# A change to a kernel

A Trainium2 kernel in raw Bass. Each change is traced through the code before it is run; then its result is given, and at the end why.

## The inputs

The reference program's inputs, by name, type and shape:

~~~text
x: float32 [625, 256]
src: int32 [20000]
dst: int32 [20000]
L0_gnn_W_l: float32 [256, 256]
L0_gnn_W_r: float32 [256, 256]
L0_gnn_b_r: float32 [256]
L0_mix_Wqkv: float32 [768, 256]
L0_mix_bqkv: float32 [768]
L0_mix_Wproj: float32 [256, 256]
L0_mix_bproj: float32 [256]
L0_mix_temperature: float32 [1, 8, 1, 1]
L0_ffn_W1: float32 [256, 1024]
L0_ffn_b1: float32 [1024]
L0_ffn_Wg: float32 [1024, 8]
L0_ffn_bg: float32 [8]
L0_ffn_Wd: float32 [8, 1024, 256]
L0_ffn_bd: float32 [8, 256]
~~~

## The kernel

This version passes the check below. Parts that the changes do not touch are left out, as marked.

~~~python
from contextlib import ExitStack
import concourse.bass as bass
from concourse import mybir
F32 = mybir.dt.float32
F16 = mybir.dt.float16
BF16 = mybir.dt.bfloat16
I32 = mybir.dt.int32
U32 = mybir.dt.uint32
ALU = mybir.AluOpType
ACT = mybir.ActivationFunctionType
AX = mybir.AxisListType
P = 128
LN_EPS = 1e-5
NORM_EPS = 1e-12
def gps_layer(nc, x, edges, w_qkv, b_qk, b_v, w_lr, b_r, w_proj, b_proj, temp,
              w1, b1, wg, bg, wd, bd, rows_sorted, out):
    N, C = out.shape
    TP = 125
    T = N // TP
    KC = C // P
    NCH = edges.shape[2]
    GC = 5
    NG = NCH // GC
    OHB = 7
    OHW = TP * (T - 1) + P
    H = temp.shape[1]
    D = C // H
    HG = P // D
    SC2 = float(D) ** 0.5
    SC = SC2 ** 0.5
    HID = w1.shape[2]
    KH = HID // P
    E = bg.shape[1]
    HALF = [(0, (N + 1) // 2), ((N + 1) // 2, N)]
    HW = HALF[0][1]
    BANK = 512
    SPLIT = [(0, BANK), (BANK, N)]
    EB = 4
    EVEN = 112
    assert (T + E - 1) % EB == 0 and EB <= T
    assert N == T * TP and NG * GC == NCH and H == 2 * HG
    with ExitStack() as ctx:
        def sb(name, shape, dt=F32):
            return ctx.enter_context(nc.sbuf_tensor(name, shape, dt))
        def sem(name):
            return ctx.enter_context(nc.semaphore(name))
        ps = ctx.enter_context(nc.psum_tensor("ps", [P, 8, BANK], F32))
        psf = ps[:, :, :].rearrange("p b n -> p (b n)")
        x_all = sb("x_all", [P, T, C])
        x_sb = x_all[0:TP]
        edges_sb = sb("edges_sb", [P, 2, NCH], I32)
        src_i, dst_i = edges_sb[0:TP, 0], edges_sb[0:TP, 1]
# ... lines 53 to 68 left out
        WD = E * KH * C
        OH = OHB * 2 * GC * OHW // 2
        BIG = 2 * KH * N
        assert OH + 6 * N <= WD + BIG and T * (N + 1) <= WD
        mem = sb("mem", [P, WD + BIG])
        wd_sb = mem[:, 0:WD].rearrange("p (e k c) -> p e k c", e=E, k=KH)
        big = mem[:, WD:WD + BIG]
        bd_sb = sb("bd_sb", [E, C])
        ident = sb("ident", [P, P])
# ... lines 78 to 80 left out
        ones_c = sb("ones_c", [P, P])
# ... lines 82 to 100 left out
        QB = P + 1
# ... lines 102 to 106 left out
        hT = big[:, 0:KH * N].rearrange("p (k n) -> p k n", k=KH)
        hT_step = big[:, KH * N:KH * N + EB * KH * TP].rearrange("p (b k n) -> p b k n", b=EB, k=KH)
# ... lines 109 to 112 left out
        RW = C + rows_sorted.shape[1]
        row = sb("row", [TP, T, RW])
        RK = rows_sorted.shape[1]
        x2n = row[:, :, 0:C]
        kept = row[:, :, C:C + RK]
        x2 = kept[:, :, 0:C]
        selp = kept[:, :, C:C + E]
# ... lines 120 to 132 left out
        MA = sb("MA", [P, 2, P])
        ks = sb("ks", [P, 2])
        vs = sb("vs", [P, 2])
        NGB = 4
# ... lines 137 to 140 left out
        PW = N + N % 2
        lgT = yT_sb[:, 0:N]
        selT = yT_sb[0:E, N:2 * N]
        perm = at_sb[0:TP, 0:T * PW // 2].bitcast(BF16).rearrange("p (t n) -> p t n", t=T)
        xs = qk_sb[0:TP, 0:3 * T * C // 2].bitcast(BF16).rearrange("p (i t c) -> p i t c", i=3, t=T)
        A = at_sb[0:TP, :].rearrange("p (t n) -> p t n", t=T)
        AT = big[0:TP, 0:T * N].rearrange("p (s n) -> p s n", s=T)
# ... lines 148 to 153 left out
        se = sb("se", [TP, T])
        eq = sb("eq", [TP, T, E])
        rk = sb("rk", [TP, T])
        tri = sb("tri", [TP, TP])
        tot = sb("tot", [TP, E, T])
# ... lines 159 to 163 left out
        STEPS = T + E - 1
# ... lines 165 to 171 left out
        stair = sb("stair", [1, 4, STEPS], I32)
# ... lines 173 to 181 left out
        in_bd = sem("in_bd")
# ... lines 183 to 242 left out
        x2_ready = sem("x2_ready")
        f_ps = sem("f_ps")
        h_ready = sem("h_ready")
        lg_ps = sem("lg_ps")
        ex_in = sem("ex_in")
        ex_ready = sem("ex_ready")
        rank_in = sem("rank_in")
        rank_ps = sem("rank_ps")
        pos_ready = sem("pos_ready")
        rows_sent = sem("rows_sent")
        rows_back = sem("rows_back")
        stair_ready = sem("stair_ready")
        hT_staged = sem("hT_staged")
        selT_ps = sem("selT_ps")
        selT_ready = sem("selT_ready")
        bd_ps = sem("bd_ps")
        acc_ready = sem("acc_ready")
        e_ps = sem("e_ps")
        out_sent = sem("out_sent")
        AW = TP + 1
        TW = (T - 1) * TP
        def a_last(t):
            return ps[:, 5 + t // 4, P * (t % 4):P * (t % 4) + AW]
        def sum_parts():
            for t in range(T):
                yield cum[:, t, 0:TW + 1], ps[0:TP, t, 0:TW + 1]
            yield cum[:, 0:4, TW + 1:N + 1], ps[0:TP, 5, :].rearrange("p (t n) -> p t n", n=P)[:, :, 1:AW]
            yield cum[:, 4, TW + 1:N + 1], ps[0:TP, 6, 1:AW]
        def at_block(s, t):
            return ps[0:TP, s, TP * t:TP * (t + 1)] if t < 4 else ps[0:TP, 5 + s // 4, TP * (s % 4):TP * (s % 4 + 1)]
        def at_parts():
            for s in range(T):
                yield AT[:, s, 0:TW], ps[0:TP, s, 0:TW]
            yield AT[:, 0:4, TW:N], ps[0:TP, 5, 0:TW].rearrange("p (s n) -> p s n", n=TP)
            yield AT[:, 4, TW:N], ps[0:TP, 6, 0:TP]
        def act_steps(g):
            return 5 if g == 0 else 4 if g % 3 == 1 else 3
        QKV_BANKS = (7, 4, 5, 6)
        JOB_M = 0
        JOB_QKT = JOB_M + 1
        JOB_U = JOB_QKT + T
        JOB_N = JOB_U + 4
        JOBS = JOB_N + 4
        FIRST = 3
        halves = [(hg, hf) for hg in range(2) for hf in range(2)]
        def groups_past(job):
            return [g for g in (OHB + 2 * job - 1, OHB + 2 * job) if OHB <= g < NG]
        def x_bank(j):
            return ps[:, 4 + j, :]
        def wide(b):
            return psf[:, BANK * b:BANK * b + T * P].rearrange("p (t n) -> p t n", n=P)[:, :, 0:TP]
        def x2T_bank(t):
            return ps[:, 4 + t % 4, 0:KC * TP].rearrange("p (c n) -> p c n", c=KC)
        RP_BANKS = ((0, 7), (2, 1))
        def tiles(row):
            return row.rearrange("p (t n) -> p t n", n=TP)
        units = [(hg, hf, m, pr) for hg in range(2) for hf in range(2) for m in range(T) for pr in range(2)]
        SLOTS = 3
        block = ctx.enter_context(nc.Block())
        @block.sync
        def _(sp):
            sp.dma_start(edges_sb[:, :, :], edges).then_inc(in_e, 16)
            sp.wait_ge(in_x, 16)
            sp.dma_start(wqkv_sb[:, :, :], w_qkv).then_inc(in_wqkv, 16)
            sp.dma_start(bqk_all[:, :], b_qk.partition_broadcast(P)).then_inc(in_bqk, 16)
            sp.dma_start(wlr_sb[:, :, :], w_lr).then_inc(in_wlr, 16)
            sp.dma_start(br_all[:, :], b_r.partition_broadcast(P)).then_inc(in_bias, 16)
            sp.dma_start(bproj_all[:, :], b_proj.partition_broadcast(P)).then_inc(in_bias, 16)
            sp.dma_start(temp_all[:, :], temp.partition_broadcast(P)).then_inc(in_bias, 16)
            sp.dma_start(bv_sb[:, :], b_v).then_inc(in_bv, 16)
            sp.dma_start(wproj_sb[:, :, :], w_proj).then_inc(in_wproj, 16)
            sp.dma_start(w1_sb[:, :, :], w1).then_inc(in_w1, 16)
            sp.dma_start(b1_sb[:, :], b1).then_inc(in_gate, 16)
            sp.wait_ge(wg_zero, 1)
            sp.dma_start(wg_sb[:, :, 0:E], wg).then_inc(in_gate, 16)
            sp.dma_start(bg_all[:, :], bg.partition_broadcast(P)).then_inc(in_gate, 16)
            sp.dma_start(bd_sb[:, :], bd).then_inc(in_bd, 16)
            sp.wait_ge(A_ready, T)
            for e in range(E):
                sp.dma_start(wd_sb[:, e, :, :], wd[:, e, :, :]).then_inc(in_wd, 16)
            sp.wait_ge(rows_sent, 16 * T)
            by_row = rows_sorted.rearrange("(t p) c -> p t c", p=TP)
            sp.dma_start(kept[0:EVEN], by_row[0:EVEN]).then_inc(rows_back, 16)
            sp.dma_start(kept[EVEN:TP], by_row[EVEN:TP]).then_inc(rows_back, 16)
        @block.gpsimd
        def _(pool):
            made = [0]
            def step(ins):
                made[0] += 1
                ins.then_inc(pool_chain, 1)
                pool.wait_ge(pool_chain, made[0])
            nc.gpsimd.memset(zeros[:, :], 0.0).then_inc(zeros_ready, 1)
            step(nc.gpsimd.iota(node_ids[:, :], pattern=[[1, OHW]], base=0, channel_multiplier=0,
                                allow_small_or_imprecise_dtypes=True))
            step(nc.gpsimd.iota(ids_m1[:, :], pattern=[[1, OHW]], base=-1, channel_multiplier=0,
                                allow_small_or_imprecise_dtypes=True))
            nc.gpsimd.iota(thr[:, :], pattern=[[TP, T + 1]], base=0, channel_multiplier=0,
                           allow_small_or_imprecise_dtypes=True).then_inc(ids_ready, 1)
            step(nc.gpsimd.memset(ident[:, :], 0.0))
            nc.gpsimd.affine_select(out=ident[:, :], in_=ident[:, :], compare_op=ALU.not_equal, fill=1.0,
                                    base=0, pattern=[[-1, P]], channel_multiplier=1).then_inc(ident_ready, 1)
            step(nc.gpsimd.memset(ones_c[:, :], 1.0))
            nc.gpsimd.iota(erank[:, :], pattern=[[-1, E]], base=E, channel_multiplier=0,
                           allow_small_or_imprecise_dtypes=True).then_inc(ranks_ready, 1)
            step(nc.gpsimd.memset(base_col[:, :], 2.0 * N * SC2 * SC2))
            step(nc.gpsimd.memset(qk[:, :, 2:4, P:QB], 1.0))
            step(nc.gpsimd.iota(step_m[:, :], pattern=[[1, STEPS]], base=-E, channel_multiplier=0,
                                allow_small_or_imprecise_dtypes=True))
            b4 = blk[:, :].rearrange("p (j d) -> p j d", d=D)
            step(nc.gpsimd.memset(blk[:, :], 1.0))
            step(nc.gpsimd.affine_select(out=b4, in_=b4, compare_op=ALU.is_ge, fill=0.0,
                                         base=0, pattern=[[-D, HG], [0, D]], channel_multiplier=1))
            step(nc.gpsimd.affine_select(out=b4, in_=b4, compare_op=ALU.is_ge, fill=0.0,
                                         base=D - 1, pattern=[[D, HG], [0, D]], channel_multiplier=-1))
            step(nc.gpsimd.memset(tri[:, :], 1.0))
            step(nc.gpsimd.affine_select(out=tri[:, :], in_=tri[:, :], compare_op=ALU.is_gt, fill=0.0,
                                         base=0, pattern=[[1, TP]], channel_multiplier=-1))
            nc.gpsimd.memset(z[:, :, C:C + 1], 1.0).then_inc(consts_ready, 1)
            pool.wait_ge(A_done, 1)
            pool.wait_ge(in_bias, 48)
            step(nc.gpsimd.tensor_tensor(br_sb[:, :], br_sb[:, :], bproj_sb[:, :], ALU.add))
            for t in range(T):
                ins = nc.gpsimd.tensor_tensor(xb[:, t, :], x_sb[:, t, :], br_sb[:, :], ALU.add)
            ins.then_inc(xb_ready, 1)
            nc.gpsimd.iota(node, pattern=[[TP, T]], base=0, channel_multiplier=1,
                           allow_small_or_imprecise_dtypes=True).then_inc(node_ready, 1)
            pool.wait_ge(node_ready, 1)
            pool.wait_ge(pos_ready, 1)
            for t in range(T):
                nc.gpsimd.indirect_dma_start(rows_sorted, bass.IndirectOffsetOnAxis(pos[:, t:t + 1], 0),
                                             kept[:, t, :], None).then_inc(rows_sent, 16)
            for t in range(T):
                pool.wait_ge(acc_ready, T + E + t)
                nc.gpsimd.indirect_dma_start(out, bass.IndirectOffsetOnAxis(node_u[:, t:t + 1], 0),
                                             x2[:, t, :], None).then_inc(out_sent, 16)
            pool.wait_ge(out_sent, 16 * T)
        @block.scalar
        def _(act):
            act.dma_start(x_all[:, :, :], x).then_inc(in_x, 16)
            act.wait_ge(root_ready, 1)
            nc.scalar.activation(root[:, :], root[:, :], ACT.Sqrt)
            def step_rows(g, first, last):
                for j in range(first, last):
                    ins = nc.scalar.activation(oh[:, g % OHB, 0, j, :], ids_m1[:, :], ACT.Sign,
                                               bias=half_src[:, g * GC + j:g * GC + j + 1])
                return ins
            def fill(g):
                if g >= OHB:
                    act.wait_ge(oh_free, g - OHB + 1)
                step_rows(g, 0, act_steps(g)).then_inc(steps_ready, 1)
            def fill_past(job):
                for g in groups_past(job):
                    fill(g)
            def square(t):
                act.wait_ge(qk_ready, t + 1)
                nc.scalar.activation(sq[:, t, :].rearrange("p (b c) -> p b c", b=4), qk[:, t, :, 0:P], ACT.Square
                                     ).then_inc(sq_ready, 1)
            act.wait_ge(ids_ready, 1)
            act.wait_ge(half_ready, 1)
            step_rows(0, 0, 3)
            act.wait_ge(var_ready, 1)
            nc.scalar.activation(rstd[:, :], rstd[:, :], ACT.Sqrt).then_inc(std_ready, 1)
            step_rows(0, 3, act_steps(0)).then_inc(steps_ready, 1)
            for j in range(3):
                own = slice(2 * TP * j, min(2 * TP * (j + 1), N))
                act.wait_ge(xT_ps, j + 1)
                nc.scalar.copy(xnT[:, :, own], x_bank(j)[:, 0:KC * (own.stop - own.start)].rearrange(
                    "p (c n) -> p c n", c=KC)).then_inc(xT_copied, 1)
# ... lines 411 to 413 left out
            for t in range(T):
                act.wait_ge(qkv_ps, T + t + 1)
                nc.scalar.copy(vz[:, t, 0:2 * C], ps[0:TP, QKV_BANKS[(T + t) % 4], :]).then_inc(vz_ready, 1)
                if t == 0:
                    act.wait_ge(sums_ready, 1)
                    nc.scalar.activation(nrm[:, :, 0, :], nrm[:, :, 0, :], ACT.Sqrt, scale=SC2)
                    nc.scalar.activation(nrm[:, :, 1, :], nrm[:, :, 1, :], ACT.Sqrt).then_inc(std_ready, 1)
# ... lines 421 to 423 left out
            for j in range(T):
                act.wait_ge(b7_full, JOB_QKT + j + 1)
                nc.scalar.copy(qkT[:, 4 * TP * j:4 * TP * (j + 1)], ps[:, 7, 0:4 * TP]).then_inc(b7_free, 1)
                fill_past(JOB_QKT + j)
            for j in range(4):
                fill_past(JOB_U + j)
            act.wait_ge(consts_ready, 1)
            for j, (hg, hf) in enumerate(halves):
                lo, hi = HALF[hf]
                act.wait_ge(b7_full, JOB_N + j + 1)
                nc.scalar.activation(rn[:, hg, lo:hi], ps[:, 7, 0:hi - lo], ACT.Identity, bias=base_col[:, :]
                                     ).then_inc(b7_free, 1)
                fill_past(JOB_N + j)
            act.wait_ge(A_done, 1)
            for n, (sums, banks) in enumerate(sum_parts()):
                if n % 2 == 0:
                    nc.scalar.copy(sums, banks).then_inc(A_copied_a, 1)
            for u, (hg, hf, m, pr) in enumerate(units):
                lo, hi = HALF[hf]
                w = hi - lo
                act.wait_ge(s_ps, u // 2 + 1)
                if u >= NGB:
                    act.wait_ge(g_used, (u - NGB) // 2 + 1)
                b = 2 * (u % SLOTS)
                nc.scalar.activation(gsq[:, u % NGB, :, 0:w], ps[0:TP, b:b + 2, 0:w], ACT.Square,
                                     bias=sc2_col[0:TP, :]).then_inc(g_ready, 1)
            for t in range(T):
                act.wait_ge(var2_ready, t + 1)
                nc.scalar.activation(rstd[:, t:t + 1], rstd[:, t:t + 1], ACT.Sqrt).then_inc(std2_ready, 1)
            for t in range(T):
                act.wait_ge(x2T_ps, t + 1)
                nc.scalar.copy(x2nT[:, :, TP * t:TP * (t + 1)], x2T_bank(t)).then_inc(x2T_ready, 1)
            act.wait_ge(in_gate, 48)
            def hidden(again):
                for k in range(KH):
                    act.wait_ge(f_ps, again * KH + k + 1)
                    nc.scalar.activation(hT[:, k, :], psf[:, 1024 * (k % 2):1024 * (k % 2) + N], ACT.Gelu,
                                         bias=b1_sb[:, k:k + 1]).then_inc(h_ready, 1)
            hidden(0)
            act.wait_ge(ex_in, 1)
            nc.scalar.activation(ex[:, :, :], lg[:, :, :], ACT.Exp).then_inc(ex_ready, 1)
            for c in range(KC):
                act.wait_ge(xsT_ps, c + 1)
                nc.scalar.copy(x2nT[:, c, :], psf[:, 1024 * c:1024 * c + N]).then_inc(xsT_ready, 1)
            hidden(1)
            act.wait_ge(stair_ready, 1)
            act.wait_ge(h_ready, 2 * KH)
            with act.Fori(0, STEPS // EB) as i:
                for b in range(EB):
                    first = act.value_load(stair[0:1, 1, bass.ds(i * EB + b, 1)], max_val=(T - 1) * TP)
                    act.wait_ge(e_ps, i * EB + (b + 1))
                    nc.scalar.copy(hT_step[:, b, :, :], hT[:, :, bass.ds(first, TP)]).then_inc(hT_staged, 1)
        @block.vector
        def _(dve):
            made = [0]
            def step(ins):
                made[0] += 1
                ins.then_inc(dve_chain, 1)
                dve.wait_ge(dve_chain, made[0])
            nc.vector.memset(root[:, :], 1.0).then_inc(root_ready, 1)
            step(nc.vector.memset(sc2_col[:, :], SC2))
            nc.vector.memset(wg_sb[:, :, :], 0.0).then_inc(wg_zero, 1)
            dve.wait_ge(in_e, 16)
            nc.vector.tensor_copy(src_f[:, :], src_i[:, :])
            step(nc.vector.tensor_copy(dst_f[:, :], dst_i[:, :]))
            nc.vector.tensor_scalar(half_src[:, :], src_f[:, :], -1.0, 0.5, ALU.mult, ALU.add).then_inc(half_ready, 1)
            dve.wait_ge(in_x, 16)
            for t in range(T):
# ... lines 492 to 495 left out
            step(ins)
            nc.vector.tensor_scalar(rstd[:, :], mv[:, :, 1], LN_EPS, None, ALU.add).then_inc(var_ready, 1)
            dve.wait_ge(ids_ready, 1)
            step(nc.vector.tensor_tensor(ge, dst_f[:, None, :].broadcast_to([TP, T + 1, NCH]),
# ... lines 500 to 502 left out
            for t in range(T):
                nc.vector.tensor_scalar(xn[:, t, :], x_sb[:, t, :], mv[:, t, 0:1], rstd[:, t:t + 1],
                                        ALU.subtract, ALU.mult).then_inc(xn_ready, 1)
            step(nc.vector.tensor_tensor(inr, ge[:, 0:T, :], ge[:, 1:T + 1, :], ALU.subtract))
            nc.vector.tensor_reduce(in_tile[:, :, :], inr.rearrange("p k (g j) -> p k g j", j=GC),
                                    AX.X, ALU.add).then_inc(flag_rows, 1)
            def fill(g):
                if g >= OHB:
                    dve.wait_ge(oh_free, g - OHB + 1)
                for j in range(GC):
                    col = g * GC + j
                    ins = nc.vector.tensor_scalar(oh[:, g % OHB, 1, j, :], node_ids[:, :], dst_f[:, col:col + 1], None,
                                                  ALU.is_equal)
                    if j >= act_steps(g):
                        ins = nc.vector.tensor_scalar(oh[:, g % OHB, 0, j, :], ids_m1[:, :], src_f[:, col:col + 1], 2.0,
                                                      ALU.is_ge, ALU.mult)
                ins.then_inc(oh_ready, 1)
            def fill_past(job):
                for g in groups_past(job):
                    fill(g)
            def biased(t):
                dve.wait_ge(qkv_ps, t + 1)
                nc.vector.tensor_tensor(qk[:, t, :, 0:P], ps[0:TP, QKV_BANKS[t % 4], :].rearrange("p (b c) -> p b c", b=4),
                                        bqk_sb[:, :].rearrange("p (b c) -> p b c", b=4), ALU.add).then_inc(qk_ready, 1)
            def head_sums(t):
                dve.wait_ge(sq_ready, t + 1)
                return nc.vector.tensor_reduce(nrm[:, t].rearrange("p w h -> p (w h)"),
                                               sq[:, t, :].rearrange("p (h d) -> p h d", d=D), AX.X, ALU.add)
# ... lines 531 to 539 left out
            nc.vector.tensor_scalar(flag_f[:, :, :], ps[0:1, 0, 0:T * NG].rearrange("p (k g) -> p k g", k=T),
                                    0.0, None, ALU.is_gt).then_inc(flag_read, 1)
            dve.wait_ge(flag_read, 1)
            ranks = erank[0:1, 0:T, None].broadcast_to([1, T, NG])
# ... lines 544 to 556 left out
            step(nc.vector.scalar_tensor_tensor(flag_g[:, :], flag_3[:, :], 128.0, flag_g[:, :], ALU.mult, ALU.add))
            nc.vector.tensor_scalar(flags[:, :], flag_g[:, :], float(E), None, ALU.add).then_inc(flags_ready, 1)
            head_sums(1)
            biased(3)
# ... lines 561 to 569 left out
            nc.vector.scalar_tensor_tensor(nrm[:, :, 0, :], nrm[:, :, 0, :], SC2,
                                           temp_sb[:, None, :].broadcast_to([TP, T, H]), ALU.mult, ALU.mult)
            nc.vector.tensor_scalar(nrm[:, :, 1, :], nrm[:, :, 1, :], SC, None, ALU.mult).then_inc(norms_ready, 1)
            dve.wait_ge(norms_ready, 1)
            for t in range(T):
# ... lines 575 to 590 left out
            for j, (hg, hf) in enumerate(halves):
                lo, hi = HALF[hf]
                dve.wait_ge(b7_full, JOB_U + j + 1)
                nc.vector.scalar_tensor_tensor(uq[:, hg, lo:hi], ps[:, 7, 0:hi - lo], ks[:, hg:hg + 1],
                                               qT[:, hg, lo:hi], ALU.add, ALU.mult).then_inc(b7_free, 1)
                fill_past(JOB_U + j)
            for j in range(4):
# ... lines 598 to 610 left out
            for k in range(4):
                hg, (lo, hi) = k // 2, HALF[k % 2]
                dve.wait_ge(g_used, T * (k + 1))
                nc.vector.scalar_tensor_tensor(yT[:, hg, lo:hi], ps[:, 6 + k % 2, 0:hi - lo], vs[:, hg:hg + 1],
                                               rn[:, hg, lo:hi], ALU.add, ALU.mult).then_inc(y_left, 1)
                dve.wait_ge(y_left, k + 1)
                nc.vector.tensor_scalar(yT[:, hg, lo:hi], yT[:, hg, lo:hi], bv_sb[:, hg:hg + 1], None, ALU.add
# ... lines 618 to 620 left out
            for n, (counts, blocks) in enumerate(at_parts()):
                dve.wait_ge(AT_ps, min(n + 1, T))
                nc.vector.tensor_copy(counts, blocks).then_inc(AT_copied, 1)
            dve.wait_ge(xb_ready, 1)
            for t in range(T + 1):
                if t < T:
# ... lines 627 to 630 left out
                    step(nc.vector.scalar_tensor_tensor(x2[:, t, :], a[:, 0:C], cnt[:, t:t + 1], xb[:, t, :],
                                                        ALU.mult, ALU.add))
                    nc.vector.tensor_tensor(x2[:, t, :], x2[:, t, :], rest[:, 0:C], ALU.add).then_inc(x2_ready, 1)
                    dve.wait_ge(x2_ready, t + 1)
                    step(nc.vector.bn_stats(bn[:, t, :], x2[:, t, :]))
# ... lines 636 to 638 left out
                if t >= 1:
                    dve.wait_ge(std2_ready, t)
                    step(nc.vector.reciprocal(rstd[:, t - 1:t], rstd[:, t - 1:t]))
                    nc.vector.tensor_scalar(x2n[:, t - 1, :], x2[:, t - 1, :], mv[:, t - 1, 0:1], rstd[:, t - 1:t],
                                            ALU.subtract, ALU.mult).then_inc(xn2_ready, 1)
            dve.wait_ge(xn2_ready, T)
            step(nc.vector.tensor_copy(xs[:, 0], x2n))
# ... lines 646 to 657 left out
            step(nc.vector.tensor_reduce(mx[:, :], lg[:, :, :], AX.X, ALU.max))
            mxb = mx[:, :, None].broadcast_to([TP, T, E])
            nc.vector.tensor_tensor(lg[:, :, :], lg[:, :, :], mxb, ALU.subtract).then_inc(ex_in, 1)
            dve.wait_ge(ex_in, 1)
            step(nc.vector.scalar_tensor_tensor(eq[:, :, :], lg[:, :, :], 0.0,
                                                erank[:, None, :].broadcast_to([TP, T, E]),
                                                ALU.is_equal, ALU.mult))
            step(nc.vector.tensor_reduce(rk[:, :], eq[:, :, :], AX.X, ALU.max))
            nc.vector.tensor_tensor(eq[:, :, :], eq[:, :, :], rk[:, :, None].broadcast_to([TP, T, E]),
                                    ALU.is_equal).then_inc(rank_in, 1)
            dve.wait_ge(rank_in, 1)
            dve.wait_ge(ex_ready, 1)
            step(nc.vector.tensor_reduce(se[:, :], ex[:, :, :], AX.X, ALU.add))
            step(nc.vector.reciprocal(se[:, :], se[:, :]))
            nc.vector.tensor_tensor(selp, eq[:, :, :], se[:, :, None].broadcast_to([TP, T, E]), ALU.mult)
            dve.wait_ge(rank_ps, 1)
            pre = ps[0:TP, 5, 0:T * E].rearrange("p (t e) -> p e t", e=E)
            step(nc.vector.tensor_copy(tot[:, :, :], ps[0:TP, 6, 0:T * E].rearrange("p (t e) -> p e t", e=E)))
            flat = [a[:, :, :].rearrange("p e t -> p (e t)") for a in (tot, inc)]
            step(nc.vector.tensor_tensor_scan(flat[1], ones_c[0:TP, 0:T * E], flat[0], 0.0, ALU.mult, ALU.add))
            step(nc.vector.tensor_tensor(at_e[:, :, :], inc[:, :, :], tot[:, :, :], ALU.subtract))
            step(nc.vector.tensor_tensor(at_e[:, :, :], at_e[:, :, :], pre, ALU.add))
            step(nc.vector.tensor_tensor(at_e[:, :, :], at_e[:, :, :], eq[:, :, :].rearrange("p t e -> p e t"),
                                         ALU.mult))
            step(nc.vector.tensor_reduce(pos_f[:, :], at_e[:, :, :].rearrange("p e t -> p t e"), AX.X, ALU.add))
            nc.vector.tensor_copy(pos[:, :], pos_f[:, :]).then_inc(pos_ready, 1)
            for t in range(T):
                nc.vector.tensor_scalar(perm[:, t, :], node_ids[:, 0:PW], pos_f[:, t:t + 1], None, ALU.is_equal
                                        ).then_inc(perm_ready, 1)
            step(nc.vector.tensor_tensor(past[:, :, :], inc[0:1, 0:E - 1, T - 1:T].broadcast_to([1, E - 1, T - 1]),
                                         thr[0:1, None, 1:T].broadcast_to([1, E - 1, T - 1]), ALU.is_gt))
            step(nc.vector.tensor_reduce(end_at[:, :], past[:, :, :], AX.X, ALU.add))
            step(nc.vector.tensor_tensor(end_at[:, :], end_at[:, :], erank[0:1, 0:E - 1], ALU.subtract))
            step(nc.vector.tensor_tensor(ended[:, :, :], step_m[:, :, None].broadcast_to([1, STEPS, E - 1]),
                                         end_at[:, None, :].broadcast_to([1, STEPS, E - 1]), ALU.is_gt))
            step(nc.vector.tensor_reduce(stair_e[:, :], ended[:, :, :], AX.X, ALU.add))
            step(nc.vector.scalar_tensor_tensor(stair_t[:, :], step_m[:, :], float(E), stair_e[:, :],
                                                ALU.add, ALU.subtract))
            nc.vector.tensor_copy(stair_f[:, 0, :], stair_e[:, :])
            nc.vector.tensor_scalar(stair_f[:, 1, :], stair_t[:, :], float(TP), None, ALU.mult)
            step(nc.vector.tensor_scalar(stair_f[:, 2, :], stair_t[:, :], float(RW), float(C), ALU.mult, ALU.add))
            step(nc.vector.scalar_tensor_tensor(stair_f[:, 3, :], stair_f[:, 2, :], float(C), stair_e[:, :],
                                                ALU.add, ALU.add))
            nc.vector.tensor_copy(stair[:, :, :], stair_f[:, :, :]).then_inc(stair_ready, 1)
            dve.wait_ge(rows_back, 32)
            nc.vector.tensor_copy(node_u[:, :], node)
            dve.wait_ge(selT_ps, 1)
            nc.vector.tensor_copy(tiles(selT), wide(5)[0:E]).then_inc(selT_ready, 1)
            for t in range(T):
                dve.wait_ge(bd_ps, t + 1)
                nc.vector.tensor_tensor(x2[:, t, :], x2[:, t, :], ps[0:TP, t, 0:C], ALU.add
                                        ).then_inc(acc_ready, 1)
            rows_flat = row[:, :, :].rearrange("p t c -> p (t c)")
            dve.wait_ge(stair_ready, 1)
            with dve.Fori(0, STEPS // EB) as i:
                for b in range(EB):
                    at_row = dve.value_load(stair[0:1, 2, bass.ds(i * EB + b, 1)], max_val=(T - 1) * RW + C)
                    at_prob = dve.value_load(stair[0:1, 3, bass.ds(i * EB + b, 1)], max_val=T * RW - 1)
                    tile_x2 = rows_flat[:, bass.ds(at_row, C)]
                    dve.wait_ge(e_ps, i * EB + (EB + b + 1))
                    dve.wait_ge(acc_ready, i * EB + (T + b))
                    nc.vector.scalar_tensor_tensor(tile_x2, ps[0:TP, b, 0:C], rows_flat[:, bass.ds(at_prob, 1)],
                                                   tile_x2, ALU.mult, ALU.add).then_inc(acc_ready, 1)
        @block.tensor
        def _(pe):
            mm = nc.tensor.matmul
            def zeroed(b):
                mm(ps[:, b, :], zeros[:, 0:P], zeros[:, :], start=True, stop=False, skip_group_check=True)
            pe.wait_ge(zeros_ready, 1)
            for n in range(18):
                zeroed(1 + n % 3)
            pe.wait_ge(ident_ready, 1)
            for j in range(3):
                first, last = 2 * j, min(2 * j + 2, T)
                pe.wait_ge(xn_ready, last)
                for c in range(KC):
                    for t in range(first, last):
                        at = TP * (c * (last - first) + t - first)
                        ins = nc.tensor.transpose(x_bank(j)[:, at:at + TP], xn[:, t, P * c:P * (c + 1)],
                                                  ident[0:TP, 0:TP])
                ins.then_inc(xT_ps, 1)
            def projected(n, t, parts):
                for lo, hi, w in parts:
                    for c in range(KC):
                        ins = mm(ps[0:TP, QKV_BANKS[n % 4], lo:hi], xnT[:, c, TP * t:TP * (t + 1)], w[:, c, :],
                                 start=(c == 0), stop=(c == KC - 1))
                ins.then_inc(qkv_ps, 1)
            pe.wait_ge(in_wqkv, 16)
            for t in range(T):
                pe.wait_ge(xT_copied, min(t // 2 + 1, 3))
                if 1 <= t < 4:
                    pe.wait_ge(xT_copied, t)
# ... lines 750 to 752 left out
                if t == 1:
                    pe.wait_ge(flag_rows, 1)
                    pe.wait_ge(ranks_ready, 1)
                    mm(ps[0:1, 0, 0:T * NG], ones_c[0:TP, 0:1], in_tile[:, :, :].rearrange("p k g -> p (k g)"),
                       start=True, stop=True).then_inc(flag_sum, 1)
            pe.wait_ge(in_wlr, 16)
            for t in range(T):
# ... lines 760 to 770 left out
            def group(g):
# ... lines 772 to 802 left out
                mm(ps[:, 6, 256:258], zeros[:, 0:P], zeros[:, 0:2], start=False, stop=False,
                   skip_group_check=True).then_inc(oh_free, 1)
            def groups_to(job):
                for g in range(FIRST + 2 * job, min(FIRST + 2 * job + 2, NG)):
                    group(g)
            def sums():
                for hg in range(2):
                    for t in range(T):
                        mm(ps[:, 7, QB * hg:QB * (hg + 1)], qk[:, t, 2 + hg, 0:P], qk[:, t, 2 + hg, :],
                           start=(t == 0), stop=(t == T - 1))
                for hg in range(2):
                    for t in range(T):
                        ins = mm(ps[:, 7, 2 * QB + hg:2 * QB + hg + 1], v[:, t, P * hg:P * (hg + 1)],
                                 ones_c[0:TP, 0:1], start=(t == 0), stop=(t == T - 1))
                ins.then_inc(b7_full, 1)
            def transposed_qk(j):
                for n in range(4 * j, 4 * j + 4):
                    part, t = n // T, n % T
                    ins = nc.tensor.transpose(ps[:, 7, TP * (n % 4):TP * (n % 4 + 1)],
                                              qk[:, t, part, 0:P], ident[0:TP, 0:TP])
                ins.then_inc(b7_full, 1)
# ... lines 824 to 833 left out
            for j, (hg, hf) in enumerate(halves):
                lo, hi = HALF[hf]
                pe.wait_ge(b7_free, JOB_U + j)
                mm(ps[:, 7, 0:hi - lo], MA[:, hg, :], qT[:, hg, lo:hi], start=True, stop=True).then_inc(b7_full, 1)
                groups_to(JOB_U + j)
            for j, (hg, hf) in enumerate(halves):
                lo, hi = HALF[hf]
                pe.wait_ge(b7_free, JOB_N + j)
                mm(ps[:, 7, 0:hi - lo], blk[:, :], uq[:, hg, lo:hi], start=True, stop=True).then_inc(b7_full, 1)
                groups_to(JOB_N + j)
            for g in range(FIRST + 2 * JOBS, NG):
# ... lines 845 to 912 left out
            for t in range(T):
                pe.wait_ge(xn2_ready, t + 1)
                if t >= 4:
                    pe.wait_ge(x2T_ready, t - 3)
                for c in range(KC):
                    ins = nc.tensor.transpose(x2T_bank(t)[:, c], x2n[:, t, P * c:P * (c + 1)], ident[0:TP, 0:TP])
                ins.then_inc(x2T_ps, 1)
            def hidden(again):
                for k in range(KH):
                    if k >= 2:
                        pe.wait_ge(h_ready, again * KH + k - 1)
                    if not again and k == KH // 2 + 2:
                        gate(0)
                    if again and k == KH - 1:
                        pe.wait_ge(rows_back, 32)
                        for t in range(T):
                            ins = nc.tensor.transpose(wide(5)[0:E, t, :], selp[:, t, :], ident[0:TP, 0:TP])
                        ins.then_inc(selT_ps, 1)
                    for lo, hi in SPLIT:
                        for c in range(KC):
                            ins = mm(psf[:, 1024 * (k % 2) + lo:1024 * (k % 2) + hi],
                                     w1_sb[:, c, P * k:P * (k + 1)], x2nT[:, c, lo:hi],
                                     start=(c == 0), stop=(c == KC - 1))
                    ins.then_inc(f_ps, 1)
            def gate(half):
                pe.wait_ge(h_ready, 4 * (half + 1))
                for lo, hi in SPLIT:
                    for i in range(4):
                        k = 4 * half + i
                        ins = mm(psf[D * i:D * (i + 1), 4 * BANK + lo:4 * BANK + hi], wg_sb[:, k, :], hT[:, k, lo:hi],
                                 start=(half == 0), stop=(half == 1), tile_position=(0, D * i),
                                 skip_group_check=True)
                if half:
                    ins.then_inc(lgT_ps, 1)
            pe.wait_ge(in_w1, 16)
            pe.wait_ge(in_gate, 48)
            pe.wait_ge(x2T_ready, T)
            hidden(0)
            gate(1)
            pe.wait_ge(lgT_copied, 1)
            for t in range(T):
                ins = mm(ps[0:TP, 4, E * t:E * (t + 1)], lgT[:, TP * t:TP * (t + 1)], part_sum[:, :],
                         start=True, stop=True)
            ins.then_inc(lg_ps, 1)
            pe.wait_ge(rank_in, 1)
            sel = eq[:, :, :].rearrange("p t e -> p (t e)")
            mm(ps[0:TP, 5, 0:T * E], tri[:, :], sel, start=True, stop=True)
            mm(ps[0:TP, 6, 0:T * E], ones_c[0:TP, 0:TP], sel, start=True, stop=True).then_inc(rank_ps, 1)
            pe.wait_ge(xs_ready, 1)
            pe.wait_ge(perm_ready, T)
            for c in range(KC):
                for lo, hi in SPLIT:
                    for n in range(3 * T):
                        ins = mm(psf[:, 1024 * c + lo:1024 * c + hi], xs[:, n // T, n % T, P * c:P * (c + 1)],
                                 perm[:, n % T, lo:hi], start=(n == 0), stop=(n == 3 * T - 1))
                ins.then_inc(xsT_ps, 1)
            pe.wait_ge(xsT_ready, KC)
            hidden(1)
            pe.wait_ge(h_ready, 2 * KH)
            pe.wait_ge(selT_ready, 1)
            pe.wait_ge(in_bd, 16)
            for t in range(T):
                mm(ps[0:TP, t, 0:C], selT[:, TP * t:TP * (t + 1)], bd_sb[:, :],
                   start=True, stop=True).then_inc(bd_ps, 1)
            pe.wait_ge(in_wd, 16 * E)
            pe.wait_ge(stair_ready, 1)
            pe.sem_inc(e_ps, EB)
            with pe.Fori(0, STEPS // EB) as i:
                for b in range(EB):
                    e = pe.value_load(stair[0:1, 0, bass.ds(i * EB + b, 1)], max_val=E - 1)
                    pe.wait_ge(hT_staged, i * EB + (b + 1))
                    pe.wait_ge(acc_ready, i * EB + (T - EB + b + 1))
                    for k in range(KH):
                        ins = mm(ps[0:TP, b, 0:C], hT_step[:, b, k, :],
                                 wd_sb[:, bass.ds(e, 1), k, :], start=(k == 0), stop=(k == KH - 1))
                    ins.then_inc(e_ps, 1)
_OUT = (625, 256)
def kernel(**inputs):
    import numpy as np
    import concourse.bacc as bacc
    from concourse.bass_utils import run_bass_kernel_spmd
    a = {k: np.asarray(v) for k, v in inputs.items()}
    def rows(w, k):
        return np.ascontiguousarray(w.reshape(k, 128, -1).transpose(1, 0, 2))
    def partitions(rows_of_tiles):
        return np.concatenate([rows_of_tiles, np.zeros((3,) + rows_of_tiles.shape[1:], rows_of_tiles.dtype)])
    tp = 125
    arrays = {
        "x": partitions(a["x"].reshape(-1, tp, 256).transpose(1, 0, 2)),
        "edges": partitions(np.stack([a[k].reshape(-1, tp).T for k in ("src", "dst")], axis=1)),
        "w_qkv": rows(a["L0_mix_Wqkv"].T, 2),
        "b_qk": a["L0_mix_bqkv"][:512].reshape(1, -1),
        "b_v": np.ascontiguousarray(a["L0_mix_bqkv"][512:].reshape(2, 128).T),
        "w_lr": rows(np.concatenate([a["L0_gnn_W_l"].T, a["L0_gnn_W_r"].T], axis=1), 2),
        "b_r": a["L0_gnn_b_r"].reshape(1, -1),
        "w_proj": rows(a["L0_mix_Wproj"].T, 2),
        "b_proj": a["L0_mix_bproj"].reshape(1, -1),
        "temp": a["L0_mix_temperature"].reshape(1, -1),
        "w1": rows(a["L0_ffn_W1"], 2),
        "b1": np.ascontiguousarray(a["L0_ffn_b1"].reshape(8, 128).T),
        "wg": rows(a["L0_ffn_Wg"], 8),
        "bg": a["L0_ffn_bg"].reshape(1, -1),
        "wd": np.ascontiguousarray(a["L0_ffn_Wd"].reshape(8, 8, 128, 256).transpose(2, 0, 1, 3)),
        "bd": np.ascontiguousarray(a["L0_ffn_bd"]),
    }
    nc = bacc.Bacc("TRN2", target_bir_lowering=False, num_devices=1)
    args = [nc.dram_tensor(f"in_{n}", v.shape, mybir.dt.from_np(v.dtype), kind="ExternalInput").ap()
            for n, v in arrays.items()]
    out = nc.dram_tensor("out_0", _OUT, F32, kind="ExternalOutput").ap()
    rows_sorted = nc.dram_tensor("rows_sorted", (625, 265), F32, kind="Internal").ap()
    gps_layer(nc, *args, rows_sorted, out)
    r = run_bass_kernel_spmd(nc, [{f"in_{n}": v for n, v in arrays.items()}], core_ids=[0])
    return r.results[0]["out_0"]
~~~

## The check

Each version is built for the chip and then run in the instruction-level simulator with its race detector on. The run must end, and the outputs must be finite and agree with the reference within bounds. A version can fail by a data race, a semaphore race, a deadlock, NaN or inf, wrong values, a read of memory that it has not written, or a refusal by the build. The simulator fills memory that was never written with NaN and refuses most reads of bytes that still belong to an earlier tile.

## Change 1, to the kernel above

~~~diff
--- before.py
+++ after.py
@@ -37,7 +37,7 @@
     SPLIT = [(0, BANK), (BANK, N)]
     EB = 4
     EVEN = 112
-    assert (T + E - 1) % EB == 0 and EB <= T
+    assert EB <= T
     assert N == T * TP and NG * GC == NCH and H == 2 * HG
     with ExitStack() as ctx:
         def sb(name, shape, dt=F32):
@@ -252,6 +252,9 @@
         rows_sent = sem("rows_sent")
         rows_back = sem("rows_back")
         stair_ready = sem("stair_ready")
+        selp_ready = sem("selp_ready")
+        bd_added = sem("bd_added")
+        first_staged = sem("first_staged")
         hT_staged = sem("hT_staged")
         selT_ps = sem("selT_ps")
         selT_ready = sem("selT_ready")
@@ -294,6 +297,10 @@
         def x2T_bank(t):
             return ps[:, 4 + t % 4, 0:KC * TP].rearrange("p (c n) -> p c n", c=KC)
         RP_BANKS = ((0, 7), (2, 1))
+        SELT_PARTS = ((7, 0, 4), (5, 4, 5))
+        FIRST_PARTS = ((0, KH // 2), (KH // 2, KH - 1), (KH - 1, KH))
+        def bd_bank(t):
+            return ps[0:TP, (2, 2, 3, 3, 6)[t], C * (t % 2):C * (t % 2 + 1)]
         def tiles(row):
             return row.rearrange("p (t n) -> p t n", n=TP)
         units = [(hg, hf, m, pr) for hg in range(2) for hf in range(2) for m in range(T) for pr in range(2)]
@@ -369,10 +376,11 @@
             pool.wait_ge(node_ready, 1)
             pool.wait_ge(pos_ready, 1)
             for t in range(T):
+                pool.wait_ge(bd_added, t + 1)
                 nc.gpsimd.indirect_dma_start(rows_sorted, bass.IndirectOffsetOnAxis(pos[:, t:t + 1], 0),
                                              kept[:, t, :], None).then_inc(rows_sent, 16)
             for t in range(T):
-                pool.wait_ge(acc_ready, T + E + t)
+                pool.wait_ge(acc_ready, E + t)
                 nc.gpsimd.indirect_dma_start(out, bass.IndirectOffsetOnAxis(node_u[:, t:t + 1], 0),
                                              x2[:, t, :], None).then_inc(out_sent, 16)
             pool.wait_ge(out_sent, 16 * T)
@@ -462,17 +470,20 @@
             hidden(0)
             act.wait_ge(ex_in, 1)
             nc.scalar.activation(ex[:, :, :], lg[:, :, :], ACT.Exp).then_inc(ex_ready, 1)
+            act.wait_ge(selT_ps, 1)
+            for bank, t0, t1 in SELT_PARTS:
+                ins = nc.scalar.copy(selT[:, TP * t0:TP * t1], ps[0:E, bank, 0:TP * (t1 - t0)])
+            ins.then_inc(selT_ready, 1)
             for c in range(KC):
                 act.wait_ge(xsT_ps, c + 1)
                 nc.scalar.copy(x2nT[:, c, :], psf[:, 1024 * c:1024 * c + N]).then_inc(xsT_ready, 1)
             hidden(1)
             act.wait_ge(stair_ready, 1)
             act.wait_ge(h_ready, 2 * KH)
-            with act.Fori(0, STEPS // EB) as i:
-                for b in range(EB):
-                    first = act.value_load(stair[0:1, 1, bass.ds(i * EB + b, 1)], max_val=(T - 1) * TP)
-                    act.wait_ge(e_ps, i * EB + (b + 1))
-                    nc.scalar.copy(hT_step[:, b, :, :], hT[:, :, bass.ds(first, TP)]).then_inc(hT_staged, 1)
+            for n in range(EB, STEPS):
+                first = act.value_load(stair[0:1, 1, n:n + 1], max_val=(T - 1) * TP)
+                act.wait_ge(e_ps, n - EB + 1)
+                nc.scalar.copy(hT_step[:, n % EB, :, :], hT[:, :, bass.ds(first, TP)]).then_inc(hT_staged, 1)
         @block.vector
         def _(dve):
             made = [0]
@@ -669,10 +680,11 @@
             dve.wait_ge(ex_ready, 1)
             step(nc.vector.tensor_reduce(se[:, :], ex[:, :, :], AX.X, ALU.add))
             step(nc.vector.reciprocal(se[:, :], se[:, :]))
-            nc.vector.tensor_tensor(selp, eq[:, :, :], se[:, :, None].broadcast_to([TP, T, E]), ALU.mult)
+            nc.vector.tensor_tensor(selp, eq[:, :, :], se[:, :, None].broadcast_to([TP, T, E]), ALU.mult
+                                    ).then_inc(selp_ready, 1)
             dve.wait_ge(rank_ps, 1)
-            pre = ps[0:TP, 5, 0:T * E].rearrange("p (t e) -> p e t", e=E)
-            step(nc.vector.tensor_copy(tot[:, :, :], ps[0:TP, 6, 0:T * E].rearrange("p (t e) -> p e t", e=E)))
+            pre = ps[0:TP, 4, P:P + T * E].rearrange("p (t e) -> p e t", e=E)
+            step(nc.vector.tensor_copy(tot[:, :, :], ps[0:TP, 4, 2 * P:2 * P + T * E].rearrange("p (t e) -> p e t", e=E)))
             flat = [a[:, :, :].rearrange("p e t -> p (e t)") for a in (tot, inc)]
             step(nc.vector.tensor_tensor_scan(flat[1], ones_c[0:TP, 0:T * E], flat[0], 0.0, ALU.mult, ALU.add))
             step(nc.vector.tensor_tensor(at_e[:, :, :], inc[:, :, :], tot[:, :, :], ALU.subtract))
@@ -684,6 +696,9 @@
             for t in range(T):
                 nc.vector.tensor_scalar(perm[:, t, :], node_ids[:, 0:PW], pos_f[:, t:t + 1], None, ALU.is_equal
                                         ).then_inc(perm_ready, 1)
+            for t in range(T):
+                dve.wait_ge(bd_ps, t + 1)
+                nc.vector.tensor_tensor(x2[:, t, :], x2[:, t, :], bd_bank(t), ALU.add).then_inc(bd_added, 1)
             step(nc.vector.tensor_tensor(past[:, :, :], inc[0:1, 0:E - 1, T - 1:T].broadcast_to([1, E - 1, T - 1]),
                                          thr[0:1, None, 1:T].broadcast_to([1, E - 1, T - 1]), ALU.is_gt))
             step(nc.vector.tensor_reduce(end_at[:, :], past[:, :, :], AX.X, ALU.add))
@@ -699,25 +714,25 @@
             step(nc.vector.scalar_tensor_tensor(stair_f[:, 3, :], stair_f[:, 2, :], float(C), stair_e[:, :],
                                                 ALU.add, ALU.add))
             nc.vector.tensor_copy(stair[:, :, :], stair_f[:, :, :]).then_inc(stair_ready, 1)
+            dve.wait_ge(stair_ready, 1)
+            firsts = [dve.value_load(stair[0:1, 1, n:n + 1], max_val=(T - 1) * TP) for n in range(EB)]
+            for k0, k1 in FIRST_PARTS:
+                dve.wait_ge(h_ready, KH + k1)
+                for n, first in enumerate(firsts):
+                    nc.vector.tensor_copy(hT_step[:, n, k0:k1, :], hT[:, k0:k1, bass.ds(first, TP)]
+                                          ).then_inc(first_staged, 1)
             dve.wait_ge(rows_back, 32)
             nc.vector.tensor_copy(node_u[:, :], node)
-            dve.wait_ge(selT_ps, 1)
-            nc.vector.tensor_copy(tiles(selT), wide(5)[0:E]).then_inc(selT_ready, 1)
-            for t in range(T):
-                dve.wait_ge(bd_ps, t + 1)
-                nc.vector.tensor_tensor(x2[:, t, :], x2[:, t, :], ps[0:TP, t, 0:C], ALU.add
-                                        ).then_inc(acc_ready, 1)
             rows_flat = row[:, :, :].rearrange("p t c -> p (t c)")
-            dve.wait_ge(stair_ready, 1)
-            with dve.Fori(0, STEPS // EB) as i:
-                for b in range(EB):
-                    at_row = dve.value_load(stair[0:1, 2, bass.ds(i * EB + b, 1)], max_val=(T - 1) * RW + C)
-                    at_prob = dve.value_load(stair[0:1, 3, bass.ds(i * EB + b, 1)], max_val=T * RW - 1)
-                    tile_x2 = rows_flat[:, bass.ds(at_row, C)]
-                    dve.wait_ge(e_ps, i * EB + (EB + b + 1))
-                    dve.wait_ge(acc_ready, i * EB + (T + b))
-                    nc.vector.scalar_tensor_tensor(tile_x2, ps[0:TP, b, 0:C], rows_flat[:, bass.ds(at_prob, 1)],
-                                                   tile_x2, ALU.mult, ALU.add).then_inc(acc_ready, 1)
+            for n in range(STEPS):
+                at_row = dve.value_load(stair[0:1, 2, n:n + 1], max_val=(T - 1) * RW + C)
+                at_prob = dve.value_load(stair[0:1, 3, n:n + 1], max_val=T * RW - 1)
+                tile_x2 = rows_flat[:, bass.ds(at_row, C)]
+                dve.wait_ge(e_ps, n + 1)
+                if n:
+                    dve.wait_ge(acc_ready, n)
+                nc.vector.scalar_tensor_tensor(tile_x2, ps[0:TP, 4 + n % EB, 0:C], rows_flat[:, bass.ds(at_prob, 1)],
+                                               tile_x2, ALU.mult, ALU.add).then_inc(acc_ready, 1)
         @block.tensor
         def _(pe):
             mm = nc.tensor.matmul
@@ -923,11 +938,6 @@
                         pe.wait_ge(h_ready, again * KH + k - 1)
                     if not again and k == KH // 2 + 2:
                         gate(0)
-                    if again and k == KH - 1:
-                        pe.wait_ge(rows_back, 32)
-                        for t in range(T):
-                            ins = nc.tensor.transpose(wide(5)[0:E, t, :], selp[:, t, :], ident[0:TP, 0:TP])
-                        ins.then_inc(selT_ps, 1)
                     for lo, hi in SPLIT:
                         for c in range(KC):
                             ins = mm(psf[:, 1024 * (k % 2) + lo:1024 * (k % 2) + hi],
@@ -956,11 +966,23 @@
             ins.then_inc(lg_ps, 1)
             pe.wait_ge(rank_in, 1)
             sel = eq[:, :, :].rearrange("p t e -> p (t e)")
-            mm(ps[0:TP, 5, 0:T * E], tri[:, :], sel, start=True, stop=True)
-            mm(ps[0:TP, 6, 0:T * E], ones_c[0:TP, 0:TP], sel, start=True, stop=True).then_inc(rank_ps, 1)
+            mm(ps[0:TP, 4, P:P + T * E], tri[:, :], sel, start=True, stop=True)
+            mm(ps[0:TP, 4, 2 * P:2 * P + T * E], ones_c[0:TP, 0:TP], sel, start=True, stop=True).then_inc(rank_ps, 1)
+            pe.wait_ge(selp_ready, 1)
+            for bank, t0, t1 in SELT_PARTS:
+                for t in range(t0, t1):
+                    ins = nc.tensor.transpose(ps[0:E, bank, TP * (t - t0):TP * (t - t0 + 1)], selp[:, t, :],
+                                              ident[0:TP, 0:TP])
+            ins.then_inc(selT_ps, 1)
+            pe.wait_ge(selT_ready, 1)
+            pe.wait_ge(in_bd, 16)
+            for t in range(T):
+                mm(bd_bank(t), selT[:, TP * t:TP * (t + 1)], bd_sb[:, :], start=True, stop=True).then_inc(bd_ps, 1)
             pe.wait_ge(xs_ready, 1)
             pe.wait_ge(perm_ready, T)
             for c in range(KC):
+                if c:
+                    pe.wait_ge(bd_added, T)
                 for lo, hi in SPLIT:
                     for n in range(3 * T):
                         ins = mm(psf[:, 1024 * c + lo:1024 * c + hi], xs[:, n // T, n % T, P * c:P * (c + 1)],
@@ -968,24 +990,21 @@
                 ins.then_inc(xsT_ps, 1)
             pe.wait_ge(xsT_ready, KC)
             hidden(1)
-            pe.wait_ge(h_ready, 2 * KH)
-            pe.wait_ge(selT_ready, 1)
-            pe.wait_ge(in_bd, 16)
-            for t in range(T):
-                mm(ps[0:TP, t, 0:C], selT[:, TP * t:TP * (t + 1)], bd_sb[:, :],
-                   start=True, stop=True).then_inc(bd_ps, 1)
             pe.wait_ge(in_wd, 16 * E)
             pe.wait_ge(stair_ready, 1)
-            pe.sem_inc(e_ps, EB)
-            with pe.Fori(0, STEPS // EB) as i:
-                for b in range(EB):
-                    e = pe.value_load(stair[0:1, 0, bass.ds(i * EB + b, 1)], max_val=E - 1)
-                    pe.wait_ge(hT_staged, i * EB + (b + 1))
-                    pe.wait_ge(acc_ready, i * EB + (T - EB + b + 1))
-                    for k in range(KH):
-                        ins = mm(ps[0:TP, b, 0:C], hT_step[:, b, k, :],
-                                 wd_sb[:, bass.ds(e, 1), k, :], start=(k == 0), stop=(k == KH - 1))
-                    ins.then_inc(e_ps, 1)
+            for n in range(STEPS):
+                e = pe.value_load(stair[0:1, 0, n:n + 1], max_val=E - 1)
+                if n >= EB:
+                    pe.wait_ge(hT_staged, n - EB + 1)
+                    pe.wait_ge(acc_ready, n - EB + 1)
+                for k in range(KH):
+                    if n < EB:
+                        for part, (k0, _) in enumerate(FIRST_PARTS):
+                            if k == k0:
+                                pe.wait_ge(first_staged, EB * part + n + 1)
+                    ins = mm(ps[0:TP, 4 + n % EB, 0:C], hT_step[:, n % EB, k, :],
+                             wd_sb[:, bass.ds(e, 1), k, :], start=(k == 0), stop=(k == KH - 1))
+                ins.then_inc(e_ps, 1)
 _OUT = (625, 256)
 def kernel(**inputs):
     import numpy as np
~~~

### Trace

1. The diff in order.
- The `STEPS % EB` assert goes.
- Semaphores `selp_ready`, `bd_added`, `first_staged` are added.
- `SELT_PARTS` uses banks 7 and 5. `bd_bank(t)` uses banks 2,2,3,3,6.
- Pool: the scatter to `rows_sorted` waits `bd_added`; the `out` scatter waits `E + t`.
- ACT: copies `selT`, and stages only steps 4..11, unrolled.
- DVE: `selp_ready` is added; `pre`/`tot` are read from bank 4; the bd adds come before the scatter; steps 0..3 are staged by DVE; the step loop is unrolled over banks 4..7.
- PE: the rank matmuls move to bank 4, selT and bd come before the permutation, and the step loop is unrolled.

2. Constants: N=625, T=5, C=256, E=8, STEPS=12, EB=4, KH=8, KC=2. Steps run n=0..11 in Python, so the removed divisibility assert protected only the removed loops.

3. Rank results in bank 4. `lg` holds columns 0..39, `pre` 128..167 and `tot` 256..295. Could PE write bank 4 while DVE reads `lg` from it? PE waits `rank_in`, which follows the DVE chain through `ex_in` on `lg` in SBUF. DVE reads `pre` and `tot` only after `rank_ps`, which sits on the second matmul; the Trainium skill says matmuls complete in program order. `start=True` clears bits, not data. This closes.

4. selT. PE waits `selp_ready`, then transposes tiles 0..3 into bank 7 columns 0..499 and tile 4 into bank 5 columns 0..124. `x2T_ready` >= T was waited before `hidden(0)`, so ACT has left bank 7. Bank 5 held gate columns 512..624, which `lgT_copied` releases. During these transposes DVE may read bank 4 only. ACT reads banks 7 and 5 after the single `selT_ps`. The destination `yT_sb[0:E, N:2N]` is disjoint from `lgT` at 0..N, which PE may have read. Widths 500 and 125 match.

5. Deadlock around selT: DVE needs `ex_ready` before `selp`. ACT gives `ex_ready` before waiting `selT_ps`. PE gives `rank_ps` before waiting `selp_ready`. PE then waits `selT_ready`, which ACT sends before its `xsT_ps` waits. No cycle.

6. bd. PE writes bank 2 columns 0..255 and increments `bd_ps` to 1, then writes bank 2 columns 256..511 with no wait. DVE runs `dve.wait_ge(bd_ps, t + 1)` and reads `bd_bank(0)`. Can the read of bank 2 for t=0 meet the write for t=1? No semaphore orders them, and the same holds for t=2 and t=3 in bank 3. The bytes are disjoint, so no datum is raced, but the Trainium skill's PSUM page counts the same bank and quadrant in use by two engines at once as a collision, whatever the columns.

7. Does that overlap occur in time? After `rank_ps`, DVE does the `tot` copy, the scan, three combines, a reduce and the `pos` copy, then five `perm` writes 626 wide: roughly 1.5 us plus 2 us. After `rank_ps`, PE does five transposes, ACT copies 500 and 125 columns (about 0.6 and 0.25 us), and PE runs five fp32 matmuls of 256 columns. The t=1 write should be over near 2.5 us and t=3 about a microsecond later, while DVE starts near 3.5 us on bank 2. By this estimate the accesses are apart, though nothing in the code guarantees it. A detector that treats a bank as one location would report it; one that goes by bytes or by time would not. This stays open as a risk.

8. Permutation matmuls. c=0 writes banks 0 and 1, last read by ACT's Gelu for k=6, covered by `h_ready` >= 8 in `gate(1)`. c=1 writes banks 2 and 3 after `bd_added` >= 5. DVE reaches the bd adds after `perm_ready`, and bd matmuls precede PE's perm wait, so this closes.

9. bd before the scatter. The add rewrites `x2[:, t]`; its earlier readers (`bn_stats`, `x2n`) are finished, by steps and `xn2_ready` >= T. Pool waits `pos_ready` and `bd_added` >= t+1 before sending tile t. `selp` is covered through `selp_ready` -> PE -> ACT -> PE -> `bd_ps` -> DVE. SP overwrites `kept` only after `rows_sent` 80, by which time PE has read `selp` and DVE the old `x2`. Rows come back with bd already added by the right probabilities, so the sum is unchanged.

10. First staging. Does `h_ready` KH+4 = 12 cover hT k 0..3 of the second pass? Its increments are 9..12, so yes; then 15 covers k 4..6 and 16 covers k 7. Each part increments `first_staged` four times: values 1..4, 5..8, 9..12. PE waits `EB*part + n + 1`: n=0 waits 1, 5, 9; n=3 waits 4, 8, 12, at k=0, 4, 7. All match.

11. Memory of `hT_step`: 5000 elements into `big`, 4*8*125 = 4000 long, beyond `hT` and within 10000. It is now written while PE still reads `x2nT` and `w1_sb` in `hidden(1)`. Lines 102-106 and 109-112, which may define those aliases, are left out, so disjointness cannot be shown. The 1000 elements of `big` left over cannot hold `x2nT` (1250), so a fit there would overlap; no printed line puts it there.

12. Middle and last steps. ACT at n=4 waits `e_ps` 1 before overwriting slot 0, and at n=11 waits 8. PE at n=4 waits `hT_staged` 1 and `acc_ready` 1; at n=11 both 8. PE and DVE share bank 4+n%4 only across these waits. DVE waits `e_ps` n+1 and `acc_ready` n, so each in-place sum follows the last; `stair_ready` precedes all value loads. The removed `pe.sem_inc` goes with the removed offsets.

13. First use of banks 4..7 by steps: bank 4 after `stair_ready`, which follows the `pre` read; 5 and 7 after `selT_ready`; 6 after `bd_added` 5. `hidden(1)` uses banks 0..3 only.

14. Output. Tile index is n - e(n) with e <= 7, so tile t is final by step t+7, count t+8 = `E + t`. The last is 12, and STEPS gives 12. `node_u` is copied on DVE before the first `acc_ready` increment, after `rows_back` 32.

15. Legality: ACT and DVE read PSUM and write SBUF in fp32. Each matmul output that the change adds or moves is at most 256 columns in one bank. Four live `firsts` registers are few.

16. Weighing. Waits, counts, arithmetic and progress close on the printed lines. The riskiest access is DVE's read of bank 2 beside PE's write of its other half; the bytes are disjoint and the long DVE chain before `bd_added` should keep them apart. Second is the unseen aliasing of `hT_step`. A pass is the likelier outcome, with a bank conflict as the main alternative.

Verdict before the run: it passes the check (chance of passing: 66 in 100).

### Result

The version failed with a data race.

~~~text
PsumBankConflict: PSUM bank conflict (core 0): DVE READ(ps) and the earlier PE WRITE(ps) both use PSUM bank 2, partitions 0-31, and nothing orders them: the earlier instruction is PE instruction #812 and engine DVE is only synchronized with PE instructions through #811.
Prior Instruction I-9475 :  PE Matmult out=[dt.float32@ps_set+1280:[[4096, 125], [1, 256]]] in=[dt.float32@bd_sb_set:[[256, 8], [1, 256]], dt.float32@yT_sb_set+750:[[1290, 8], [1, 125]]] start_tensor_calc=True stop_tensor_calc=True tile_size=(32, 128) tile_position=(0, 0)  update:S[bd_ps]++1
Current Instruction I-1213 : DVE TensorTensor wait:S[bd_ps]>=1 out=[dt.float32@row_set+256:[[2605, 125], [1, 256]]] in=[dt.float32@row_set+256:[[2605, 125], [1, 256]], dt.float32@ps_set+1024:[[4096, 125], [1, 256]]] op=AluOpType.add  update:S[bd_added]++1
~~~

## Trying a fix

Step 6 found this: with `bd_ps` at 1, DVE instruction I-1213 reads `bd_bank(0)` in bank 2 while PE #812 (I-9475) writes `bd_bank(1)` there. Bank 3 repeats the slip. Each read must await the last write to its bank: counts 2, 2, 4, 4, 5.

~~~diff
--- before.py
+++ after.py
@@ -698,5 +698,5 @@
                                         ).then_inc(perm_ready, 1)
             for t in range(T):
-                dve.wait_ge(bd_ps, t + 1)
+                dve.wait_ge(bd_ps, min(2 * (t // 2) + 2, T))
                 nc.vector.tensor_tensor(x2[:, t, :], x2[:, t, :], bd_bank(t), ALU.add).then_inc(bd_added, 1)
             step(nc.vector.tensor_tensor(past[:, :, :], inc[0:1, 0:E - 1, T - 1:T].broadcast_to([1, E - 1, T - 1]),
~~~

The waits become 2, 2, 4, 4, 5, so both writes of banks 2 and 3 finish before DVE reads either half. PE issues all five bd matmuls without waiting for `bd_added`, so no cycle arises, and `bd_added` still reaches 5 before banks 2 and 3 are reused. The remaining risk is a later fault the first message hid, chiefly memory shared by the earlier staging into `hT_step` with views in the left-out lines. Chance of passing: 83 in 100.

The patched version passed the check.

The pass confirms that the counts 2, 2, 4, 4, 5 supply the missing order, and no further fault showed; the patched version was not run on a chip. It cures the fault. It gives up the overlap of DVE's add for tile 0 or 2 with PE's matmul for tile 1 or 3. Awaiting the last write is not the only order that serves: PE could wait for `bd_added` before its second write to a bank, or `bd_bank` could give each tile its own bank, say 2, 3, 5, 6 and 7; both are untested.

## Why change 1 failed

The deciding rule is in the Trainium skill's PSUM page: two engines conflict by bank and 32-partition quadrant, even at disjoint columns. The old kernel read `ps[0:TP, t, 0:C]`, one bank per tile, which made `t + 1` sufficient. On a chip the skill gives `PSUM_COLLISION` and mostly wrong data for the reader if the two accesses overlap in time.

The trace in hindsight. Step 6 found the exact pair and the right rule, then step 7 weighed them down to an open risk with a timing estimate: "The t=1 write should be over near 2.5 us" against a DVE start near 3.5 us. A long DVE chain is not order between two engines, and step 6 itself says "No semaphore orders them". Step 16 repeated the error, weighing disjoint bytes and likely spacing as protection, and its claim that the waits close is false for `bd_ps`. Step 6 alone was enough to forecast the bank conflict.

Step 11's doubt about `hT_step` aliasing is no shown fault. The patched version keeps those same staging lines and passes.

To carry over. When a change packs two matmul outputs into one PSUM bank, check that every write by another engine to that bank, in the 32-partition quadrants that the reader touches, is ordered before the read or after it, whatever its columns. Do not let estimated durations stand in for a semaphore.
